# A hand-synchronised single-core kernel for LoRA-conditioned MoE feed-forward with a shared expert, split-float32r matmuls and rolled routed loops

A Trainium2 kernel in raw Bass, reviewed for correctness before it was run.

## The reference

~~~python
import numpy as np
import jax
import jax.numpy as jnp
def _softmax(x, axis=-1):
    return jax.nn.softmax(x, axis=axis)
def _gelu(x):
    return jax.nn.gelu(x, approximate=True)
def _silu(x):
    return jax.nn.silu(x)
def _sigmoid(x):
    return jax.nn.sigmoid(x)
def _layernorm(x, axis=-1, eps=1e-05):
    m = jnp.mean(x, axis=axis, keepdims=True)
    v = jnp.var(x, axis=axis, keepdims=True)
    return (x - m) / jnp.sqrt(v + eps)
def _scatter_add(tgt, idx, src, axis=0):
    return tgt.at[idx].add(src)
def _segment_sum(src, seg, n):
    return jax.ops.segment_sum(src, seg, n)
kernel_name = 'mk_adaln_ffn_d1_seqx_r8_8ae90f'
def setup_inputs(seed: int=0):
    np.random.seed(seed)
    _w = jnp.asarray
    def _rec_inputs():
        import jax
        import jax.numpy as jnp
        _rk = jax.random.key(seed)
        x = -7.109e-05 + 0.9999 * jax.random.normal(jax.random.fold_in(_rk, 1), (32, 32, 256), jnp.float32)
        _lenS = 32 - jax.random.randint(jax.random.fold_in(_rk, 7), (32,), 0, max(1, 32 // 4) + 1, jnp.int32)
        _lenS2 = 32 - jax.random.randint(jax.random.fold_in(_rk, 8), (32,), 0, max(1, 32 // 4) + 1, jnp.int32)
        itok_B_0_6 = jax.random.randint(jax.random.fold_in(_rk, 11), (32,), 0, 7, jnp.int32)
        return (x, itok_B_0_6)
    x, itok_B_0_6 = _rec_inputs()
    def _L0_cond_setup():
        import jax, jax.numpy as jnp
        import numpy as np
        B, T, D_IN, D_OUT = (16, 256, 256, 256)
        N_ADAPTERS, RANK = (8, 16)
        key = jax.random.key(seed)
        k_x, k_w, k_a, k_b, k_s, k_idx = jax.random.split(key, 6)
        x = jax.random.normal(k_x, (B, T, D_IN), dtype=jnp.float32)
        W = jax.random.normal(k_w, (D_OUT, D_IN), dtype=jnp.float32) * (1.0 / np.sqrt(D_IN))
        A = jax.random.normal(k_a, (N_ADAPTERS, RANK, D_IN), dtype=jnp.float32) * 0.02
        Bm = jax.random.normal(k_b, (N_ADAPTERS, D_OUT, RANK), dtype=jnp.float32) * 0.02
        scalings = jnp.ones((N_ADAPTERS,), dtype=jnp.float32)
        adapter_idx = jax.random.randint(k_idx, (B,), 0, N_ADAPTERS, dtype=jnp.int32)
        return {'x': x, 'W': W, 'A': A, 'Bm': Bm, 'scalings': scalings, 'adapter_idx': adapter_idx}
    _L0_cond_all = _L0_cond_setup()
    _L0_cond_in = {k: v for k, v in _L0_cond_all.items() if k in ('W', 'A', 'Bm', 'scalings')}
    del _L0_cond_all
    def _L0_ffn_setup():
        import jax, jax.numpy as jnp
        import numpy as np
        B, S, H = (2, 256, 256)
        E, K = (16, 4)
        I_MOE, I_SH = (176, 704)
        key = jax.random.key(seed)
        ks = jax.random.split(key, 9)
        def w(k, shape, fan_in):
            return jax.random.normal(k, shape, jnp.float32) * fan_in ** (-0.5)
        return {'hidden_states': jax.random.normal(ks[0], (B, S, H), jnp.float32), 'router_w': w(ks[1], (E, H), H), 'w_gate': w(ks[2], (E, H, I_MOE), H), 'w_up': w(ks[3], (E, H, I_MOE), H), 'w_down': w(ks[4], (E, I_MOE, H), I_MOE), 'sh_gate': w(ks[5], (H, I_SH), H), 'sh_up': w(ks[6], (H, I_SH), H), 'sh_down': w(ks[7], (I_SH, H), I_SH), 'sh_gate_w': w(ks[8], (H, 1), H)}
    _L0_ffn_all = _L0_ffn_setup()
    _L0_ffn_in = {k: v for k, v in _L0_ffn_all.items() if k in ('router_w', 'w_gate', 'w_up', 'w_down', 'sh_gate', 'sh_up', 'sh_down', 'sh_gate_w')}
    del _L0_ffn_all
    return {'x': x, 'itok_B_0_6': itok_B_0_6, 'L0_cond_W': _L0_cond_in['W'], 'L0_cond_A': _L0_cond_in['A'], 'L0_cond_Bm': _L0_cond_in['Bm'], 'L0_cond_scalings': _L0_cond_in['scalings'], 'L0_ffn_router_w': _L0_ffn_in['router_w'], 'L0_ffn_w_gate': _L0_ffn_in['w_gate'], 'L0_ffn_w_up': _L0_ffn_in['w_up'], 'L0_ffn_w_down': _L0_ffn_in['w_down'], 'L0_ffn_sh_gate': _L0_ffn_in['sh_gate'], 'L0_ffn_sh_up': _L0_ffn_in['sh_up'], 'L0_ffn_sh_down': _L0_ffn_in['sh_down'], 'L0_ffn_sh_gate_w': _L0_ffn_in['sh_gate_w']}
def reference(x, itok_B_0_6, L0_cond_W, L0_cond_A, L0_cond_Bm, L0_cond_scalings, L0_ffn_router_w, L0_ffn_w_gate, L0_ffn_w_up, L0_ffn_w_down, L0_ffn_sh_gate, L0_ffn_sh_up, L0_ffn_sh_down, L0_ffn_sh_gate_w):
    import jax
    import jax.numpy as jnp
    def _L0_cond_ref(x, W, A, Bm, scalings, adapter_idx):
        import jax, jax.numpy as jnp
        import numpy as np
        B, T, D_IN, D_OUT = (16, 256, 256, 256)
        N_ADAPTERS, RANK = (8, 16)
        H = jnp.einsum('btd,od->bto', x, W)
        A_b = A[adapter_idx]
        B_b = Bm[adapter_idx]
        s_b = scalings[adapter_idx]
        xa = jnp.einsum('btd,brd->btr', x, A_b)
        delta = jnp.einsum('btr,bor->bto', xa, B_b)
        delta = jax.lax.stop_gradient(delta * s_b[:, None, None])
        return H + delta
    def _L0_ffn_ref(hidden_states, router_w, w_gate, w_up, w_down, sh_gate, sh_up, sh_down, sh_gate_w):
        import jax, jax.numpy as jnp
        import numpy as np
        B, S, H = (2, 256, 256)
        E, K = (16, 4)
        I_MOE, I_SH = (176, 704)
        orig = hidden_states.shape
        h = hidden_states.reshape(-1, orig[-1])
        N = h.shape[0]
        logits = h @ router_w.T
        probs = jax.nn.softmax(logits.astype(jnp.float32), axis=-1)
        top_vals, top_idx = jax.lax.top_k(probs, K)
        top_vals = top_vals / jnp.maximum(top_vals.sum(-1, keepdims=True), 1e-09)
        top_vals = top_vals.astype(h.dtype)
        comb = jnp.zeros((N, E), h.dtype).at[jnp.arange(N)[:, None], top_idx].add(top_vals)
        g = jnp.einsum('nh,ehi->eni', h, w_gate)
        u = jnp.einsum('nh,ehi->eni', h, w_up)
        y = jnp.einsum('eni,eih->enh', jax.nn.silu(g) * u, w_down)
        routed = jnp.einsum('enh,ne->nh', y, comb)
        shared = jax.nn.silu(h @ sh_gate) * (h @ sh_up) @ sh_down
        sg = jax.nn.sigmoid(h @ sh_gate_w)
        return (routed + sg * shared).reshape(orig)
    x = x + _L0_ffn_ref(_L0_cond_ref(x, L0_cond_W, L0_cond_A, L0_cond_Bm, L0_cond_scalings, itok_B_0_6), L0_ffn_router_w, L0_ffn_w_gate, L0_ffn_w_up, L0_ffn_w_down, L0_ffn_sh_gate, L0_ffn_sh_up, L0_ffn_sh_down, L0_ffn_sh_gate_w)
    return x
_drawn_inputs = setup_inputs
def setup_inputs(seed=0):
    import zlib
    import numpy as np
    out = dict(_drawn_inputs(seed))
    spreads = {'L0_cond_scalings': (1.0, 0.6)}
    factors = {}
    for name, (base, spread) in spreads.items():
        noise = np.random.default_rng([zlib.crc32(name.encode()), seed]).standard_normal(out[name].shape)
        drawn = base * np.exp(spread * noise) if base else spread * noise
        out[name] = jnp.asarray(drawn.astype(out[name].dtype))
    for name, factor in factors.items():
        out[name] = (out[name] * factor).astype(out[name].dtype)
    return out
~~~

## The kernel

A first version; none has passed the check yet.

The kernel computes x plus a gated mixture-of-experts feed-forward over an adapter-conditioned projection. It keeps activations transposed in SBUF and splits every matmul operand into a float32r high part and a low remainder. Five full shared chunks, one half-width shared chunk that packs gate and up into one bank, and 22 routed chunks run through a two-slot pipeline over all five engines. Top-4 routing is done on the Vector engine, and the combine weights are replicated through a DRAM scratch into per-chunk broadcast tiles.

~~~python
from contextlib import ExitStack
import concourse.bass as bass
from concourse import mybir
F32 = mybir.dt.float32
F32R = mybir.dt.float32r
I32 = mybir.dt.int32
U32 = mybir.dt.uint32
ALU = mybir.AluOpType
ACT = mybir.ActivationFunctionType
AX_X = mybir.AxisListType.X
P = 128
HALF = 512
TOP_K = 4
def adaln_moe_ffn(nc, x, adapter_idx, cond_w, cond_a, cond_b, scalings, router_w, w_gate, w_up,
                  w_down, sh_gate, sh_up, sh_down, sh_gate_w, out):
    B, T, D = x.shape
    N = B * T
    NT = N // P
    KD = D // P
    NH = N // HALF
    TPH = HALF // P
    NA, RANK, _ = cond_a.shape
    E, _, I = w_gate.shape
    IS = sh_gate.shape[1]
    SF = IS // P
    SR = IS - SF * P
    RC = E * I // P
    FIRST_ROUTED = SF + 1
    CHUNKS = SF + 1 + RC
    GRAIN = 16
    REP = I // GRAIN
    LOADS = 2
    EL, CL = E // LOADS, RC // LOADS
    assert NA * RANK == P and 2 * SR == P and E * I == RC * P and NH == 2 and KD == 2
    assert I % GRAIN == 0 and RC % 2 == 0 and FIRST_ROUTED % 2 == 0 and EL * I == CL * P
    BH = B // NH
    x_tok = x.rearrange("b t d -> (b t) d").rearrange("(n p) d -> p n d", p=P)
    out_tok = out.rearrange("b t d -> (b t) d").rearrange("(n p) d -> p n d", p=P)
    comb_rows = nc.dram_tensor("comb_rows", [E * REP, N], F32, kind="Internal").ap()
    with ExitStack() as ctx:
        def sb(name, shape, dt=F32):
            return ctx.enter_context(nc.sbuf_tensor(name, shape, dt))
        def sem(name):
            return ctx.enter_context(nc.semaphore(name))
        x_sb = sb("x_sb", [P, NT, D])
        cond_w_sb = sb("cond_w_sb", [P, KD, D])
        cond_a_sb = sb("cond_a_sb", [P, D])
        cond_b_sb = sb("cond_b_sb", [P, KD, NA, RANK])
        router_sb = sb("router_sb", [E, D])
        shw_sb = sb("shw_sb", [P, KD, 1])
        idx_sb = sb("idx_sb", [P, B], I32)
        scale_sb = sb("scale_sb", [P, 1])
        shared_gu = sb("shared_gu", [P, 2, KD, IS])
        shared_d = sb("shared_d", [P, SF + 1, D])
        routed_gu = sb("routed_gu", [P, 2, KD, E * I])
        routed_d = sb("routed_d", [P, RC, D])
        ident = sb("ident", [P, P])
        xT_hi = sb("xT_hi", [P, KD, N], F32R)
        xT_lo = sb("xT_lo", [P, KD, N], F32R)
        condT_hi = sb("condT_hi", [P, 8, P], F32R)
        condT_lo = sb("condT_lo", [P, 8, P], F32R)
        xa = sb("xa", [P, HALF])
        xa_hi = sb("xa_hi", [P, HALF], F32R)
        xa_lo = sb("xa_lo", [P, HALF], F32R)
        part_i = sb("part_i", [P, 1], I32)
        part_a = sb("part_a", [P, 1], I32)
        adapter_of_part = sb("adapter_of_part", [P, 1])
        idx_f = sb("idx_f", [P, B])
        adapter_coef = sb("adapter_coef", [P, B])
        hT_hi = sb("hT_hi", [P, KD, N], F32R)
        hT_lo = sb("hT_lo", [P, KD, N], F32R)
        gates_w = sb("gates_w", [P, KD, P])
        gates_hi = sb("gates_hi", [P, KD, P], F32R)
        gates_lo = sb("gates_lo", [P, KD, P], F32R)
        logitsT = sb("logitsT", [E, N])
        sg = sb("sg", [P, N])
        mx = sb("mx", [P, NT])
        shifted = sb("shifted", [P, NT, E])
        expd = sb("expd", [P, NT, E])
        den = sb("den", [P, NT])
        rden = sb("rden", [P, NT])
        probs = sb("probs", [P, NT, E])
        top = sb("top", [P, NT, 8])
        top_i = sb("top_i", [P, NT, 8], U32)
        top_f = sb("top_f", [P, NT, 8])
        experts = sb("experts", [P, E])
        hit = sb("hit", [P, NT, E, TOP_K])
        picked = sb("picked", [P, NT, E])
        topsum = sb("topsum", [P, NT])
        rtop = sb("rtop", [P, NT])
        kept = sb("kept", [P, NT, E])
        comb = sb("comb", [P, NT, E])
        combT = sb("combT", [P, P])
        gu_hi = sb("gu_hi", [P, 2, 2, KD, P], F32R)
        gu_lo = sb("gu_lo", [P, 2, 2, KD, P], F32R)
        dn_hi = sb("dn_hi", [P, 2, D], F32R)
        dn_lo = sb("dn_lo", [P, 2, D], F32R)
        comb_bc = sb("comb_bc", [P, 2, N])
        silu = sb("silu", [P, 2, HALF])
        up = sb("up", [P, 2, HALF])
        inner = sb("inner", [P, 2, HALF])
        inner_hi = sb("inner_hi", [P, 2, HALF], F32R)
        inner_lo = sb("inner_lo", [P, 2, HALF], F32R)
        outT = comb_bc
        acc = [[ctx.enter_context(nc.psum_tensor(f"acc_{o}_{t}", [P, HALF], F32)) for t in range(NH)]
               for o in range(KD)]
        gate_ps = [ctx.enter_context(nc.psum_tensor(f"gate_ps{t}", [P, HALF], F32)) for t in range(NH)]
        up_ps = [ctx.enter_context(nc.psum_tensor(f"up_ps{t}", [P, HALF], F32)) for t in range(NH)]
        wT_ps, abT_ps = gate_ps[0], gate_ps[1]
        routerT_ps = up_ps[0]
        xa_ps = [up_ps[0], up_ps[1]]
        h_ps = acc
        gates_ps = [gate_ps[0], gate_ps[1]]
        tok_ps = up_ps[0]
        combT_ps = gate_ps[0]
        x_in = [sem(f"x_in{t}") for t in range(NH)]
        cond_in = sem("cond_in")
        small_in = sem("small_in")
        shared_in = sem("shared_in")
        routed_in = [sem(f"routed_in{q}") for q in range(LOADS)]
        ident_ready = sem("ident_ready")
        pool_step = sem("pool_step")
        coef_ready = sem("coef_ready")
        condT_ready = sem("condT_ready")
        routerT_ready = sem("routerT_ready")
        xT_ready = sem("xT_ready")
        cond_hi_done = sem("cond_hi_done")
        cond_lo_done = sem("cond_lo_done")
        x_hi_done = sem("x_hi_done")
        x_lo_done = sem("x_lo_done")
        gates_w_done = sem("gates_w_done")
        gates_hi_done = sem("gates_hi_done")
        gates_lo_done = sem("gates_lo_done")
        xa_ready = sem("xa_ready")
        xa_done = sem("xa_done")
        xa_hi_done = sem("xa_hi_done")
        xa_lo_done = sem("xa_lo_done")
        delta_read = sem("delta_read")
        h_ready = sem("h_ready")
        h_hi_done = sem("h_hi_done")
        h_lo_done = sem("h_lo_done")
        gates_ready = sem("gates_ready")
        logits_copied = sem("logits_copied")
        tanh_done = sem("tanh_done")
        sg_done = sem("sg_done")
        tok_ready = sem("tok_ready")
        shifted_done = sem("shifted_done")
        exp_done = sem("exp_done")
        dve_step = sem("dve_step")
        comb_done = sem("comb_done")
        combT_ready = sem("combT_ready")
        combT_copied = sem("combT_copied")
        rows_out = sem("rows_out")
        comb_in = [sem(f"comb_in{b}") for b in range(2)]
        wgu_hi_done = sem("wgu_hi_done")
        wgu_lo_done = sem("wgu_lo_done")
        wdn_hi_done = sem("wdn_hi_done")
        wdn_lo_done = sem("wdn_lo_done")
        gate_ready = sem("gate_ready")
        up_ready = sem("up_ready")
        silu_done = sem("silu_done")
        up_done = sem("up_done")
        inner_done = sem("inner_done")
        inner_hi_done = sem("inner_hi_done")
        inner_lo_done = sem("inner_lo_done")
        down_done = sem("down_done")
        accT_a = sem("accT_a")
        accT_v = sem("accT_v")
        outT_ready = sem("outT_ready")
        out_done = sem("out_done")
        stored = sem("stored")
        def unit_of(f, t):
            return f * NH + t
        def slot_of(f):
            return f % 2
        def shared_parts(f):
            s = slot_of(f)
            if f < SF:
                cols = slice(f * P, (f + 1) * P)
                gu = [(gu_lo[:, s, g, :, :], gu_hi[:, s, g, :, :], shared_gu[:, g, :, cols]) for g in range(2)]
                return gu, [(dn_lo[:, s, :], dn_hi[:, s, :], shared_d[:, f, :])]
            gu = [(gu_lo[:, s, 0, :, g * SR:(g + 1) * SR], gu_hi[:, s, 0, :, g * SR:(g + 1) * SR],
                   shared_gu[:, g, :, SF * P:IS]) for g in range(2)]
            return gu, [(dn_lo[0:SR, s, :], dn_hi[0:SR, s, :], shared_d[0:SR, SF, :])]
        def routed_parts(c, s):
            gu = [(gu_lo[:, s, g, :, :], gu_hi[:, s, g, :, :], routed_gu[:, g, :, bass.ds(c * P, P)])
                  for g in range(2)]
            return gu, [(dn_lo[:, s, :], dn_hi[:, s, :], routed_d[:, bass.ds(c, 1), :].rearrange("p c d -> p (c d)"))]
        block = ctx.enter_context(nc.Block())
        @block.sync
        def _(sp):
            for t in range(NH):
                tiles = slice(t * TPH, (t + 1) * TPH)
                sp.dma_start(x_sb[:, tiles, :], x_tok[:, tiles, :]).then_inc(x_in[t], 16)
            for g, w in enumerate((sh_gate, sh_up)):
                sp.dma_start(shared_gu[:, g, :, :], w.rearrange("(k p) i -> p k i", p=P)).then_inc(shared_in, 16)
            sp.dma_start(shared_d[:, 0:SF, :],
                         sh_down[0:SF * P, :].rearrange("(c p) d -> p c d", p=P)).then_inc(shared_in, 16)
            sp.dma_start(shared_d[0:SR, SF, :], sh_down[SF * P:IS, :]).then_inc(shared_in, 16)
            dn_rows = w_down.rearrange("e i d -> (e i) d").rearrange("(c p) d -> p c d", p=P)
            for q in range(LOADS):
                for g, w in enumerate((w_gate, w_up)):
                    for k in range(KD):
                        dst = routed_gu[:, g, k, q * EL * I:(q + 1) * EL * I].rearrange("p (e i) -> p e i", i=I)
                        src = w[q * EL:(q + 1) * EL, k * P:(k + 1) * P, :].rearrange("e p i -> p e i")
                        sp.dma_start(dst, src).then_inc(routed_in[q], 16)
                cs = slice(q * CL, (q + 1) * CL)
                sp.dma_start(routed_d[:, cs, :], dn_rows[:, cs, :]).then_inc(routed_in[q], 16)
            sp.wait_ge(combT_copied, 1)
            rows = comb_rows.rearrange("(e r) n -> e r n", r=REP)
            for n in range(NT):
                src = combT[n * E:(n + 1) * E, :].unsqueeze(1).to_broadcast([E, REP, P])
                sp.dma_start(rows[:, :, n * P:(n + 1) * P], src).then_inc(rows_out, 16)
            sp.wait_ge(rows_out, 16 * NT)
            def spread(c, pair, b):
                per = P // GRAIN
                src = comb_rows[bass.ds(c * per, per), :].unsqueeze(1).to_broadcast([per, GRAIN, N])
                sp.dma_start(comb_bc[:, b, :], src).then_inc(comb_in[b], 16)
            for b in range(2):
                spread(b, 0, b)
            with sp.Fori(1, RC // 2) as i:
                for b in range(2):
                    sp.wait_ge(up_done, (2 * i + b - 2 + FIRST_ROUTED) * NH + NH)
                    spread(2 * i + b, i, b)
            for t in range(NH):
                tiles = slice(t * TPH, (t + 1) * TPH)
                sp.wait_ge(out_done, 2 * (t + 1))
                sp.dma_start(out_tok[:, tiles, :], x_sb[:, tiles, :]).then_inc(stored, 16)
            sp.wait_ge(stored, 16 * NH)
        @block.gpsimd
        def _(pool):
            nc.gpsimd.memset(ident[:], 0.0).then_inc(pool_step, 1)
            pool.wait_ge(pool_step, 1)
            nc.gpsimd.affine_select(out=ident[:], in_=ident[:], compare_op=ALU.not_equal, fill=1.0, base=0,
                                    pattern=[[-1, P]], channel_multiplier=1).then_inc(ident_ready, 1)
            nc.gpsimd.memset(gates_w[:], 0.0).then_inc(gates_w_done, 1)
            nc.gpsimd.iota(part_i[:], pattern=[[0, 1]], base=0, channel_multiplier=1).then_inc(pool_step, 1)
            nc.gpsimd.iota(experts[:], pattern=[[1, E]], base=0, channel_multiplier=0,
                           allow_small_or_imprecise_dtypes=True).then_inc(pool_step, 1)
            def low_parts(f, s, gu, dn):
                pool.wait_ge(wgu_hi_done, f + 1)
                for dst, hi, raw in gu:
                    last = nc.gpsimd.tensor_tensor(dst, raw, hi.bitcast(F32), ALU.subtract)
                last.then_inc(wgu_lo_done, 1)
                pool.wait_ge(wdn_hi_done, f + 1)
                for dst, hi, raw in dn:
                    last = nc.gpsimd.tensor_tensor(dst, raw, hi.bitcast(F32), ALU.subtract)
                last.then_inc(wdn_lo_done, 1)
            for f in range(FIRST_ROUTED):
                low_parts(f, slot_of(f), *shared_parts(f))
            with pool.Fori(0, RC // 2) as i:
                for b in range(2):
                    low_parts(2 * i + (b + FIRST_ROUTED), b, *routed_parts(2 * i + b, b))
        @block.scalar
        def _(act):
            act.dma_start(cond_w_sb[:], cond_w.rearrange("(k p) d -> p k d", p=P)).then_inc(cond_in, 16)
            act.dma_start(cond_a_sb[:], cond_a.rearrange("a r d -> (a r) d")).then_inc(cond_in, 16)
            for k in range(KD):
                act.dma_start(cond_b_sb[:, k, :, :],
                              cond_b[:, k * P:(k + 1) * P, :].rearrange("a p r -> p a r")).then_inc(cond_in, 16)
            act.dma_start(router_sb[:], router_w).then_inc(cond_in, 16)
            act.dma_start(shw_sb[:], sh_gate_w.rearrange("(k p) o -> p k o", p=P),
                          allow_slow_non_contiguous=True).then_inc(small_in, 16)
            act.dma_start(idx_sb[:], adapter_idx.rearrange("(a b) -> a b", a=1).to_broadcast([P, B])).then_inc(small_in, 16)
            act.dma_start(scale_sb[:], scalings.rearrange("(a o) -> a o", o=1).unsqueeze(1)
                          .to_broadcast([NA, RANK, 1]), allow_slow_non_contiguous=True).then_inc(small_in, 16)
            for j, ps in enumerate((wT_ps, abT_ps)):
                act.wait_ge(condT_ready, j + 1)
                nc.scalar.activation(condT_hi[:, 4 * j:4 * j + 4, :].rearrange("p b c -> p (b c)"), ps[:, :],
                                     ACT.Copy).then_inc(cond_hi_done, 1)
            for t in range(NH):
                for k in range(KD):
                    act.wait_ge(xT_ready, t * KD + k + 1)
                    nc.scalar.activation(xT_hi[:, k, t * HALF:(t + 1) * HALF], acc[k][t][:, :],
                                         ACT.Copy).then_inc(x_hi_done, 1)
            act.wait_ge(gates_w_done, 3)
            nc.scalar.activation(gates_hi[:], gates_w[:], ACT.Copy).then_inc(gates_hi_done, 1)
            def high_parts(gu, dn):
                for _, dst, raw in gu:
                    last = nc.scalar.activation(dst, raw, ACT.Copy)
                last.then_inc(wgu_hi_done, 1)
                for _, dst, raw in dn:
                    last = nc.scalar.activation(dst, raw, ACT.Copy)
                last.then_inc(wdn_hi_done, 1)
            for t in range(NH):
                act.wait_ge(xa_done, t + 1)
                if t:
                    act.wait_ge(delta_read, t)
                nc.scalar.activation(xa_hi[:], xa[:], ACT.Copy).then_inc(xa_hi_done, 1)
                for o in range(KD):
                    act.wait_ge(h_ready, t * KD + o + 1)
                    nc.scalar.activation(hT_hi[:, o, t * HALF:(t + 1) * HALF], h_ps[o][t][:, :],
                                         ACT.Copy).then_inc(h_hi_done, 1)
            act.wait_ge(shared_in, 16 * 4)
            high_parts(*shared_parts(0))
            for t in range(NH):
                cols = slice(t * HALF, (t + 1) * HALF)
                act.wait_ge(gates_ready, t + 1)
                nc.scalar.activation(logitsT[:, cols], gates_ps[t][0:E, :], ACT.Copy).then_inc(logits_copied, 1)
                for q in range(2):
                    last = nc.scalar.activation(sg[q * 64:(q + 1) * 64, cols], gates_ps[t][64:P, :],
                                                ACT.Tanh, scale=0.5)
                last.then_inc(tanh_done, 1)
            act.wait_ge(shifted_done, 1)
            nc.scalar.activation(expd[:], shifted[:], ACT.Exp).then_inc(exp_done, 1)
            def gate_half(f, t, rows=P):
                n = unit_of(f, t)
                act.wait_ge(gate_ready, n + 1)
                if not (isinstance(n, int) and n < NH):
                    act.wait_ge(inner_done, n - (NH - 1))
                nc.scalar.activation(silu[0:rows, t, :], gate_ps[t][0:rows, :], ACT.Silu).then_inc(silu_done, 1)
            def high_half(f, t, rows=P):
                n = unit_of(f, t)
                act.wait_ge(inner_done, n + 1)
                if not (isinstance(n, int) and n < NH):
                    act.wait_ge(down_done, n - (NH - 1))
                nc.scalar.activation(inner_hi[0:rows, t, :], inner[0:rows, t, :],
                                     ACT.Copy).then_inc(inner_hi_done, 1)
            def chunk(f, parts, rows=P):
                gate_half(f, 0, rows)
                high_half(f, 0, rows)
                if parts:
                    gu, dn = parts
                    first = isinstance(f, int) and f == 0
                    if not first:
                        act.wait_ge(up_ready, unit_of(f, 0))
                    for _, dst, raw in gu:
                        last = nc.scalar.activation(dst, raw, ACT.Copy)
                    last.then_inc(wgu_hi_done, 1)
                gate_half(f, 1, rows)
                if parts:
                    if not first:
                        act.wait_ge(down_done, unit_of(f, 0))
                    for _, dst, raw in dn:
                        last = nc.scalar.activation(dst, raw, ACT.Copy)
                    last.then_inc(wdn_hi_done, 1)
                high_half(f, 1, rows)
            for f in range(FIRST_ROUTED):
                if f + 1 == FIRST_ROUTED:
                    act.wait_ge(routed_in[0], 16 * (2 * KD + 1))
                nxt = shared_parts(f + 1) if f + 1 < FIRST_ROUTED else routed_parts(0, slot_of(f + 1))
                chunk(f, nxt, P if f < SF else SR)
            def pair(i, more=True):
                for b in range(2):
                    chunk(2 * i + (b + FIRST_ROUTED),
                          routed_parts(2 * i + (b + 1), 1 - b) if more or b == 0 else None)
            with act.Fori(0, CL // 2) as i:
                pair(i)
            for q in range(1, LOADS):
                act.wait_ge(routed_in[q], 16 * (2 * KD + 1))
            with act.Fori(CL // 2, RC // 2 - 1) as i:
                pair(i)
            pair(RC // 2 - 1, more=False)
            for t in range(NH):
                act.wait_ge(down_done, unit_of(CHUNKS - 1, t) + 1)
                nc.scalar.activation(outT[:, 0, t * HALF:(t + 1) * HALF], acc[0][t][:, :],
                                     ACT.Copy).then_inc(accT_a, 1)
        @block.vector
        def _(dve):
            steps = [0]
            def step(ins):
                steps[0] += 1
                ins.then_inc(dve_step, 1)
                dve.wait_ge(dve_step, steps[0])
            dve.wait_ge(small_in, 16 * 3)
            dve.wait_ge(pool_step, 3)
            step(nc.vector.tensor_single_scalar(part_a[:], part_i[:], RANK.bit_length() - 1, ALU.arith_shift_right))
            step(nc.vector.tensor_copy(adapter_of_part[:], part_a[:]))
            step(nc.vector.tensor_copy(idx_f[:], idx_sb[:]))
            step(nc.vector.tensor_scalar(adapter_coef[:], idx_f[:], adapter_of_part[:, 0:1], scale_sb[:, 0:1],
                                         ALU.is_equal, ALU.mult))
            for j, ps in enumerate((wT_ps, abT_ps)):
                dve.wait_ge(cond_hi_done, j + 1)
                blocks = slice(4 * j, 4 * j + 4)
                nc.vector.tensor_tensor(condT_lo[:, blocks, :].rearrange("p b c -> p (b c)"), ps[:, :],
                                        condT_hi[:, blocks, :].rearrange("p b c -> p (b c)").bitcast(F32),
                                        ALU.subtract).then_inc(cond_lo_done, 1)
            dve.wait_ge(routerT_ready, 1)
            dve.wait_ge(gates_w_done, 1)
            nc.vector.tensor_copy(gates_w[:, :, 0:E],
                                  routerT_ps[:, 0:KD * E].rearrange("p (k e) -> p k e", e=E)).then_inc(gates_w_done, 1)
            nc.vector.tensor_copy(gates_w[:, :, 64:P], shw_sb[:].to_broadcast([P, KD, 64])).then_inc(gates_w_done, 1)
            for t in range(NH):
                for k in range(KD):
                    cols = slice(t * HALF, (t + 1) * HALF)
                    dve.wait_ge(x_hi_done, t * KD + k + 1)
                    nc.vector.tensor_tensor(xT_lo[:, k, cols], acc[k][t][:, :], xT_hi[:, k, cols].bitcast(F32),
                                            ALU.subtract).then_inc(x_lo_done, 1)
            dve.wait_ge(gates_hi_done, 1)
            nc.vector.tensor_tensor(gates_lo[:], gates_w[:], gates_hi[:].bitcast(F32),
                                    ALU.subtract).then_inc(gates_lo_done, 1)
            for t in range(NH):
                dve.wait_ge(xa_ready, t + 1)
                if t:
                    dve.wait_ge(xa_lo_done, t)
                    dve.wait_ge(xa_hi_done, t)
                nc.vector.tensor_tensor(
                    xa[:].rearrange("p (b t) -> p b t", t=T), xa_ps[t][:, :].rearrange("p (b t) -> p b t", t=T),
                    adapter_coef[:, t * BH:(t + 1) * BH].unsqueeze(2).to_broadcast([P, BH, T]),
                    ALU.mult).then_inc(xa_done, 1)
                dve.wait_ge(xa_hi_done, t + 1)
                nc.vector.tensor_tensor(xa_lo[:], xa[:], xa_hi[:].bitcast(F32), ALU.subtract).then_inc(xa_lo_done, 1)
                for o in range(KD):
                    cols = slice(t * HALF, (t + 1) * HALF)
                    dve.wait_ge(h_hi_done, t * KD + o + 1)
                    nc.vector.tensor_tensor(hT_lo[:, o, cols], h_ps[o][t][:, :], hT_hi[:, o, cols].bitcast(F32),
                                            ALU.subtract).then_inc(h_lo_done, 1)
            def over_experts(v):
                return v[:].unsqueeze(2).to_broadcast([P, NT, E])
            tok = tok_ps[:, 0:NT * E].rearrange("p (n e) -> p n e", e=E)
            dve.wait_ge(tok_ready, 1)
            step(nc.vector.tensor_reduce(mx[:], tok, AX_X, ALU.max))
            nc.vector.tensor_tensor(shifted[:], tok, over_experts(mx), ALU.subtract).then_inc(shifted_done, 1)
            dve.wait_ge(tanh_done, NH)
            nc.vector.tensor_scalar(sg[:], sg[:], 0.5, 0.5, ALU.mult, ALU.add).then_inc(sg_done, 1)
            dve.wait_ge(exp_done, 1)
            step(nc.vector.tensor_reduce(den[:], expd[:], AX_X, ALU.add))
            step(nc.vector.reciprocal(rden[:], den[:]))
            step(nc.vector.tensor_tensor(probs[:], expd[:], over_experts(rden), ALU.mult))
            dve.wait_ge(sg_done, 1)
            def unit(f, t, weight, rows=P, up_rows=None):
                n = unit_of(f, t)
                static = isinstance(n, int)
                up_src = up_ps[t][0:rows, :] if up_rows is None else gate_ps[t][up_rows, :]
                dve.wait_ge(up_ready, n + 1)
                if not (static and n < NH):
                    dve.wait_ge(inner_done, n - (NH - 1))
                nc.vector.tensor_tensor(up[0:rows, t, :], up_src, weight, ALU.mult).then_inc(up_done, 1)
                dve.wait_ge(up_done, n + 1)
                dve.wait_ge(silu_done, n + 1)
                if not (static and n < NH):
                    dve.wait_ge(inner_hi_done, n - (NH - 1))
                    dve.wait_ge(inner_lo_done, n - (NH - 1))
                nc.vector.tensor_tensor(inner[0:rows, t, :], up[0:rows, t, :], silu[0:rows, t, :],
                                        ALU.mult).then_inc(inner_done, 1)
                dve.wait_ge(inner_hi_done, n + 1)
                nc.vector.tensor_tensor(inner_lo[0:rows, t, :], inner[0:rows, t, :],
                                        inner_hi[0:rows, t, :].bitcast(F32),
                                        ALU.subtract).then_inc(inner_lo_done, 1)
            def choose():
                for n in range(NT):
                    last = nc.vector.max(top[:, n, :], probs[:, n, :])
                step(last)
                for n in range(NT):
                    last = nc.vector.max_index(top_i[:, n, :], top[:, n, :], probs[:, n, :])
                step(last)
            def weigh():
                step(nc.vector.tensor_copy(top_f[:], top_i[:]))
                step(nc.vector.tensor_tensor(
                    hit[:], experts[:].unsqueeze(1).unsqueeze(3).to_broadcast([P, NT, E, TOP_K]),
                    top_f[:, :, 0:TOP_K].unsqueeze(2).to_broadcast([P, NT, E, TOP_K]), ALU.is_equal))
                step(nc.vector.tensor_reduce(picked[:], hit[:], AX_X, ALU.add))
                step(nc.vector.tensor_reduce(topsum[:], top[:, :, 0:TOP_K], AX_X, ALU.add))
                step(nc.vector.tensor_scalar(topsum[:], topsum[:], 1e-9, None, ALU.max))
                step(nc.vector.reciprocal(rtop[:], topsum[:]))
                step(nc.vector.tensor_tensor(kept[:], picked[:], probs[:], ALU.mult))
                nc.vector.tensor_tensor(comb[:], kept[:], over_experts(rtop), ALU.mult).then_inc(comb_done, 1)
            for f in range(FIRST_ROUTED):
                for t in range(NH):
                    cols = slice(t * HALF, (t + 1) * HALF)
                    if f < SF:
                        unit(f, t, sg[:, cols])
                    else:
                        unit(f, t, sg[0:SR, cols], SR, slice(SR, 2 * SR))
                    if (f, t) == (0, 0):
                        choose()
                    if (f, t) == (0, 1):
                        weigh()
                    if (f, t) == (1, 1):
                        dve.wait_ge(combT_ready, 1)
                        nc.vector.tensor_copy(combT[:], combT_ps[:, 0:P]).then_inc(combT_copied, 1)
            def pair(i):
                for b in range(2):
                    dve.wait_ge(comb_in[b], (i + 1) * 16)
                    for t in range(NH):
                        unit(2 * i + (b + FIRST_ROUTED), t, comb_bc[:, b, t * HALF:(t + 1) * HALF])
            with dve.Fori(0, RC // 2) as i:
                pair(i)
            for t in range(NH):
                dve.wait_ge(down_done, unit_of(CHUNKS - 1, t) + 1)
                nc.vector.tensor_copy(outT[:, 1, t * HALF:(t + 1) * HALF], acc[1][t][:, :]).then_inc(accT_v, 1)
            for t in range(NH):
                for q, ps in enumerate((gate_ps[t], up_ps[t])):
                    tiles = slice(t * TPH + 2 * q, t * TPH + 2 * q + 2)
                    dve.wait_ge(outT_ready, 2 * t + q + 1)
                    nc.vector.tensor_tensor(x_sb[:, tiles, :].rearrange("p n d -> p (n d)"), ps[:, :],
                                            x_sb[:, tiles, :].rearrange("p n d -> p (n d)"),
                                            ALU.add).then_inc(out_done, 1)
        @block.tensor
        def _(pe):
            def product(dst, pairs, first=True, last=True):
                terms = []
                for w_hi, w_lo, m_hi, m_lo in pairs:
                    terms += [(w_hi, m_hi), (w_hi, m_lo), (w_lo, m_hi)]
                for j, (w, m) in enumerate(terms):
                    mm = nc.tensor.matmul(dst, w, m, start=first and j == 0, stop=last and j == len(terms) - 1)
                return mm
            pe.wait_ge(ident_ready, 1)
            pe.wait_ge(cond_in, 16 * (3 + KD))
            for k in range(KD):
                for o in range(KD):
                    mm = nc.tensor.transpose(wT_ps[:, (KD * k + o) * P:(KD * k + o + 1) * P],
                                             cond_w_sb[:, o, k * P:(k + 1) * P], ident[:])
            mm.then_inc(condT_ready, 1)
            for k in range(KD):
                nc.tensor.transpose(abT_ps[:, k * P:(k + 1) * P], cond_a_sb[:, k * P:(k + 1) * P], ident[:])
            for o in range(KD):
                mm = nc.tensor.transpose(abT_ps[:, (KD + o) * P:(KD + o + 1) * P],
                                         cond_b_sb[:, o, :, :].rearrange("p a r -> p (a r)"), ident[:])
            mm.then_inc(condT_ready, 1)
            for k in range(KD):
                mm = nc.tensor.transpose(routerT_ps[:, k * E:(k + 1) * E], router_sb[:, k * P:(k + 1) * P],
                                         ident[0:E, 0:E])
            mm.then_inc(routerT_ready, 1)
            for t in range(NH):
                pe.wait_ge(x_in[t], 16)
                for k in range(KD):
                    for j in range(TPH):
                        mm = nc.tensor.transpose(acc[k][t][:, j * P:(j + 1) * P],
                                                 x_sb[:, t * TPH + j, k * P:(k + 1) * P], ident[:])
                    mm.then_inc(xT_ready, 1)
            def w_block(k, o):
                return condT_hi[:, KD * k + o, :], condT_lo[:, KD * k + o, :]
            def a_block(k):
                return condT_hi[:, 4 + k, :], condT_lo[:, 4 + k, :]
            def b_block(o):
                return condT_hi[:, 4 + KD + o, :], condT_lo[:, 4 + KD + o, :]
            pe.wait_ge(cond_lo_done, 2)
            pe.wait_ge(gates_w_done, 3)
            for t in range(NH):
                cols = slice(t * HALF, (t + 1) * HALF)
                pe.wait_ge(x_lo_done, (t + 1) * KD)
                product(xa_ps[t][:, :], [(*a_block(k), xT_hi[:, k, cols], xT_lo[:, k, cols])
                                         for k in range(KD)]).then_inc(xa_ready, 1)
                for o in range(KD):
                    product(h_ps[o][t][:, :], [(*w_block(k, o), xT_hi[:, k, cols], xT_lo[:, k, cols])
                                               for k in range(KD)], last=False)
                pe.wait_ge(xa_lo_done, t + 1)
                for o in range(KD):
                    mm = product(h_ps[o][t][:, :], [(*b_block(o), xa_hi[:], xa_lo[:])], first=False)
                    mm.then_inc(h_ready, 1)
                nc.tensor.nop().then_inc(delta_read, 1)
            pe.wait_ge(gates_lo_done, 1)
            for t in range(NH):
                cols = slice(t * HALF, (t + 1) * HALF)
                pe.wait_ge(h_lo_done, (t + 1) * KD)
                product(gates_ps[t][:, :], [(gates_hi[:, k, :], gates_lo[:, k, :], hT_hi[:, k, cols], hT_lo[:, k, cols])
                                            for k in range(KD)]).then_inc(gates_ready, 1)
            pe.wait_ge(logits_copied, NH)
            pe.wait_ge(xa_done, NH)
            for n in range(NT):
                mm = nc.tensor.transpose(tok_ps[:, n * E:(n + 1) * E], logitsT[:, n * P:(n + 1) * P],
                                         ident[0:E, 0:E])
            mm.then_inc(tok_ready, 1)
            pe.wait_ge(tanh_done, NH)
            def gate_up(f, t, s, short=False, after_short=False):
                n = unit_of(f, t)
                fresh = isinstance(n, int) and n < NH
                cols = slice(t * HALF, (t + 1) * HALF)
                if t == 0:
                    pe.wait_ge(wgu_lo_done, f + 1)
                def operands(g):
                    return [(gu_hi[:, s, g, k, :], gu_lo[:, s, g, k, :], hT_hi[:, k, cols], hT_lo[:, k, cols])
                            for k in range(KD)]
                if not fresh:
                    pe.wait_ge(silu_done, n - (NH - 1))
                if after_short:
                    pe.wait_ge(up_done, n - (NH - 1))
                mm = product(gate_ps[t][:, :], operands(0)).then_inc(gate_ready, 1)
                if short:
                    nc.tensor.nop().then_inc(up_ready, 1)
                    return
                if fresh:
                    pe.wait_ge(shifted_done, 1)
                else:
                    pe.wait_ge(up_done, n - (NH - 1))
                product(up_ps[t][:, :], operands(1)).then_inc(up_ready, 1)
            def down(f, t, s, first=False, last=False, rows=P):
                n = unit_of(f, t)
                if t == 0:
                    pe.wait_ge(wdn_lo_done, f + 1)
                pe.wait_ge(inner_lo_done, n + 1)
                for o in range(KD):
                    w = slice(o * P, (o + 1) * P)
                    mm = product(acc[o][t][:, :], [(dn_hi[0:rows, s, w], dn_lo[0:rows, s, w],
                                                    inner_hi[0:rows, t, :], inner_lo[0:rows, t, :])],
                                 first=first, last=last)
                mm.then_inc(down_done, 1)
            for f in range(FIRST_ROUTED):
                short = f == SF
                if f == 2:
                    pe.wait_ge(comb_done, 1)
                    pe.wait_ge(silu_done, unit_of(f, 0) - (NH - 1))
                    nc.tensor.transpose(combT_ps[:, 0:P], comb[:].rearrange("p n e -> p (n e)"),
                                        ident[:]).then_inc(combT_ready, 1)
                    pe.wait_ge(combT_copied, 1)
                for t in range(NH):
                    gate_up(f, t, slot_of(f), short)
                    if t:
                        down(f, 0, slot_of(f), first=f == 0, rows=SR if short else P)
                    elif f:
                        down(f - 1, 1, slot_of(f - 1), first=f == 1)
            def pair(i, after_short=False, last=False):
                for b in range(2):
                    f = 2 * i + (b + FIRST_ROUTED)
                    gate_up(f, 0, b, after_short=after_short and b == 0)
                    down(f - 1, 1, 1 - b, rows=SR if after_short and b == 0 else P)
                    gate_up(f, 1, b, after_short=after_short and b == 0)
                    down(f, 0, b, last=last and b == 1)
            pair(0, after_short=True)
            with pe.Fori(1, RC // 2 - 1) as i:
                pair(i)
            pair(RC // 2 - 1, last=True)
            down(CHUNKS - 1, 1, 1, last=True)
            for t in range(NH):
                pe.wait_ge(accT_a, t + 1)
                pe.wait_ge(accT_v, t + 1)
                pe.wait_ge(up_done, unit_of(CHUNKS - 1, t) + 1)
                pe.wait_ge(silu_done, unit_of(CHUNKS - 1, t) + 1)
                for q, ps in enumerate((gate_ps[t], up_ps[t])):
                    for j in range(2):
                        n = t * TPH + 2 * q + j
                        for k in range(KD):
                            mm = nc.tensor.transpose(ps[:, (j * KD + k) * P:(j * KD + k + 1) * P],
                                                     outT[:, k, n * P:(n + 1) * P], ident[:])
                    mm.then_inc(outT_ready, 1)
_INS = ['x', 'itok_B_0_6', 'L0_cond_W', 'L0_cond_A', 'L0_cond_Bm', 'L0_cond_scalings', 'L0_ffn_router_w',
        'L0_ffn_w_gate', 'L0_ffn_w_up', 'L0_ffn_w_down', 'L0_ffn_sh_gate', 'L0_ffn_sh_up', 'L0_ffn_sh_down',
        'L0_ffn_sh_gate_w']
def kernel(**inputs):
    import numpy as _np
    import concourse.bacc as _bacc
    from concourse import mybir as _mybir
    from concourse.bass_utils import run_bass_kernel_spmd as _run
    nc = _bacc.Bacc("TRN2", target_bir_lowering=False, num_devices=1)
    arrays, args = {}, []
    for name in _INS:
        a = _np.ascontiguousarray(inputs[name])
        arrays[f"in_{name}_dram"] = a
        args.append(nc.dram_tensor(f"in_{name}_dram", a.shape, _mybir.dt.from_np(a.dtype), kind="ExternalInput").ap())
    out = nc.dram_tensor("out_0_dram", inputs["x"].shape, _mybir.dt.float32, kind="ExternalOutput").ap()
    adaln_moe_ffn(nc, *args, out)
    r = _run(nc, [arrays], core_ids=[0])
    return r.results[0]["out_0_dram"]
~~~

## The check

The check is the build for the chip, then a run in the instruction-level simulator with its race detector on. The run must end, and the outputs must be finite and agree with the reference within bounds. The ways it can end:

A. it passes
B. a data race: two accesses to the same memory (SBUF, PSUM or DRAM) that nothing orders, a PSUM bank conflict among them
C. a semaphore race: a wait that different increments can meet, or an increment or clear that is not ordered with a wait and can change what the wait sees
D. deadlock or hang: instructions wait on each other for ever, whether the build finds the cycle, the simulator stops, or the run times out
E. NaN or inf turns up in an output or on the way
F. wrong values: finite, but they differ from the reference by more than the check allows
G. a read of memory that was never written or still holds another tile's data, or an access out of bounds
H. the build refuses the kernel: no space, an operand or instruction that the hardware rules do not allow, or a check of the builder such as low-precision accumulation
I. the chip stops the program with an error

## The review, before the run

Sizes: N=1024, SF=5, SR=64, RC=22, FIRST_ROUTED=6, CHUNKS=28, so there are 56 units.

**Space.** The SBUF tensors sum to about 205,200 bytes per partition, below roughly 208 KiB. PSUM uses exactly eight banks. About 60 semaphores are used.

**Weight slots.** ACT rewrites `gu_hi` for chunk f after `act.wait_ge(up_ready, unit_of(f, 0))`, evaluated in chunk f-1. That is 2(f-1) increments, so both units of f-2 have been read. `dn_hi` is guarded the same way by `down_done`. Pool's low parts follow through `wgu_hi_done` and `wdn_hi_done`. Safe.

**Activation slots.** `silu`, `up` and `inner` are reused after counts of n-1, which covers unit n-2. `inner_lo` is protected through `inner_hi_done`, because ACT first waits `down_done`. Safe.

**Banks.** `routerT_ps`, `xa_ps` and `tok_ps` share `up_ps[0]`; `gates_w_done` 3, `xa_done` 2 and `shifted_done` 1 separate them. `combT_ps` waits `silu_done` 3 and is released by `combT_copied`. `acc` passes from x transposes to h to the accumulator through `x_lo_done` and `h_lo_done`. Start flags fall only on chunk 0 and stop flags only on chunk 27.

**Broadcast tiles.** `spread` for pair i waits for (2i+b-2+6)*2+2 of `up_done`, the last reader of that buffer. `comb_in[b]` has one transfer in flight. The row index h//16 matches E*REP = 176 rows. `outT` reuses `comb_bc` only after `down_done` 55 and 56.

**DMA counts.** `cond_in` 80, `small_in` 48, `shared_in` 64, `routed_in` 80 and `rows_out` 128 all match their waits. The sources of `scale_sb` and `comb_bc` are 3-D against 2-D destinations with equal element counts. Whether the builder accepts that is a smaller doubt.

**Deadlock.** At f=2 PE waits `combT_copied`. DVE reaches that copy after unit 3, which needs `up_ready` 4, `down_done` 2 and `gate_ready` 4 from PE, all already issued. The routed order closes as well.

**Same-engine reads on DVE.** Every one goes through `step`, through DVE's own wait on `up_done` or `sg_done`, or through a round trip via ACT.

**Values.** Adapter masking, transposes, top-4 renormalisation and the tanh form of sigmoid agree with the reference. The split products drop only low times low. No unwritten rows are read, since the short chunk uses `0:SR` throughout.

**The half-width chunk (f=5, units 10 and 11).** Both gate and up land in `gate_ps[t]`. The final matmul increments `gate_ready`, and then the code does `nc.tensor.nop().then_inc(up_ready, 1)`. DVE takes its operand from `gate_ps[t][up_rows, :]` and waits only `up_ready` n+1. It does not wait `gate_ready` before that read.

The Trainium skill, "PSUM — Partial Sum Buffer", says a nop is handled by the sequencer. Its increment can fire once earlier matmuls are dispatched, before they complete. If the detector models this, nothing orders the six gate matmuls of unit 10 with the DVE read of partitions 64 to 127. The later `silu_done` wait comes after that read.

The same nop also mixes with matmul increments on `up_ready`. Before unit 10's nop, PE has waited `inner_lo_done` 9, `silu_done` 9 and `wgu_lo_done` 6. None of these proves that unit 9's up matmul finished, so the wait for 10 could be met by the wrong increment.

The other nop, on `delta_read`, is harmless. ACT has already waited `h_ready` 2, which sits on a matmul.

In this chunk ACT reads partitions 0 to 63 of the bank while DVE reads 64 to 127. These are different quadrants, which the same page allows. PE's rewrite waits both `silu_done` and `up_done` through `after_short`. A checker working on whole banks would object here too.

The place that deserves the least trust is the `short` branch of `gate_up` together with the `up_rows` read in `unit`. If PE nops are treated as completing in engine order, the kernel has a good chance.

Chances: A 31%, B 34%, C 14%, D 3%, E 1%, F 3%, G 2%, H 11%, I 1%.

Forecast: B.

## The result

The version failed with a semaphore race.

~~~text
SemaphoreRace: DVE (I-795) waits for semaphore $147 up_ready >= 10, which can be met by PE (I-1231) (incremented it to 10) and also by PE (I-1248) (incremented it to 11): on hardware the wait may pass after either.
~~~

## The repair

A later version passed the same check. Against the failing version:

~~~diff
--- before.py
+++ after.py
@@ -135,7 +135,6 @@
         xa_done = sem("xa_done")
         xa_hi_done = sem("xa_hi_done")
         xa_lo_done = sem("xa_lo_done")
-        delta_read = sem("delta_read")
         h_ready = sem("h_ready")
         h_hi_done = sem("h_hi_done")
         h_lo_done = sem("h_lo_done")
@@ -285,7 +284,7 @@
             for t in range(NH):
                 act.wait_ge(xa_done, t + 1)
                 if t:
-                    act.wait_ge(delta_read, t)
+                    act.wait_ge(h_ready, t * KD)
                 nc.scalar.activation(xa_hi[:], xa[:], ACT.Copy).then_inc(xa_hi_done, 1)
                 for o in range(KD):
                     act.wait_ge(h_ready, t * KD + o + 1)
@@ -305,7 +304,7 @@
             nc.scalar.activation(expd[:], shifted[:], ACT.Exp).then_inc(exp_done, 1)
             def gate_half(f, t, rows=P):
                 n = unit_of(f, t)
-                act.wait_ge(gate_ready, n + 1)
+                act.wait_ge(gate_ready if rows == P else up_ready, n + 1)
                 if not (isinstance(n, int) and n < NH):
                     act.wait_ge(inner_done, n - (NH - 1))
                 nc.scalar.activation(silu[0:rows, t, :], gate_ps[t][0:rows, :], ACT.Silu).then_inc(silu_done, 1)
@@ -488,12 +487,14 @@
                                             ALU.add).then_inc(out_done, 1)
         @block.tensor
         def _(pe):
-            def product(dst, pairs, first=True, last=True):
+            def product(dst, pairs, first=True, last=True, begun=None):
                 terms = []
                 for w_hi, w_lo, m_hi, m_lo in pairs:
                     terms += [(w_hi, m_hi), (w_hi, m_lo), (w_lo, m_hi)]
                 for j, (w, m) in enumerate(terms):
                     mm = nc.tensor.matmul(dst, w, m, start=first and j == 0, stop=last and j == len(terms) - 1)
+                    if j == 0 and begun is not None:
+                        mm.then_inc(begun, 1)
                 return mm
             pe.wait_ge(ident_ready, 1)
             pe.wait_ge(cond_in, 16 * (3 + KD))
@@ -539,7 +540,6 @@
                 for o in range(KD):
                     mm = product(h_ps[o][t][:, :], [(*b_block(o), xa_hi[:], xa_lo[:])], first=False)
                     mm.then_inc(h_ready, 1)
-                nc.tensor.nop().then_inc(delta_read, 1)
             pe.wait_ge(gates_lo_done, 1)
             for t in range(NH):
                 cols = slice(t * HALF, (t + 1) * HALF)
@@ -566,10 +566,10 @@
                     pe.wait_ge(silu_done, n - (NH - 1))
                 if after_short:
                     pe.wait_ge(up_done, n - (NH - 1))
-                mm = product(gate_ps[t][:, :], operands(0)).then_inc(gate_ready, 1)
                 if short:
-                    nc.tensor.nop().then_inc(up_ready, 1)
+                    product(gate_ps[t][:, :], operands(0), begun=gate_ready).then_inc(up_ready, 1)
                     return
+                product(gate_ps[t][:, :], operands(0)).then_inc(gate_ready, 1)
                 if fresh:
                     pe.wait_ge(shifted_done, 1)
                 else:
~~~

## Which parts matter

Each of these was run through the same check:

- only the part of the repair at lines 288 to 288 (from `act.wait_ge(delta_read, t)`) of the failing version: failed with a semaphore race, as before
- only the part of the repair at lines 308 to 308 (from `act.wait_ge(gate_ready, n + 1)`) of the failing version: failed with a semaphore race, as before
- only the part of the repair at lines 491 to 491 (from `def product(dst, pairs, first=True, last=True):`) of the failing version: failed with a semaphore race, as before
- the repair without its part at lines 138 to 138 (from `delta_read = sem("delta_read")`) of the failing version: passed the check
- the repair without its part at lines 308 to 308 (from `act.wait_ge(gate_ready, n + 1)`) of the failing version: failed with a data race ("PsumBankConflict: PSUM bank conflict (core 0): Activation READ(gate_ps0) and the earlier PE WRITE(gate_ps0) both use PSUM bank 4, partitions 0-31, and nothing orders them: the earlier instruction is PE instruction #275 and engine Activation is only synchronized with PE instructions through #270. Two engines may not access one 2048-byte PSUM bank within the same 32-partition quadrant at the same time, reads included and whether or not their bytes overlap (here partitions 0-127 on PE and 0-63 on Activation): the bank is one single-ported RAM per partition ")
- the repair without its part at lines 497 to 497 (from `return mm`) of the failing version: deadlocked ("DeadlockException: Deadlock detected! / simulate(): machine quiescent with 17 timeline(s) still parked — deadlock: /   core 0 I-1308: parked on DeviceAcquire { device: Engine { engine: PE, component: WAIT_STAGE }, role: OTHER, parts: DeviceParts { mask: 65535, mode: 0 } }")

## Why

**The fault.** `up_ready` is meant to count finished units: `dve.wait_ge(up_ready, n + 1)` takes the value n+1 as proof that unit n's up product is in PSUM. For units 0 to 9 the increment sits on the last up matmul. For the half-width chunk, units 10 and 11, it sits on a different kind of instruction: `nc.tensor.nop().then_inc(up_ready, 1)`.

**The message.** A wait for 10 on DVE is unit 9 (f=4, t=1). Unit 9's up product is the tenth increment, I-1231. Counting on in PE's code:

- `down(4, 0)` has two waits and six matmuls.
- `gate_up(5, 0)` has two waits and six matmuls.
- The nop is next, the 17th instruction, I-1248.

The four waits are `wdn_lo_done` 5, `inner_lo_done` 9, `wgu_lo_done` 6 and `silu_done` 9. The two activation waits reach no further than unit 8. ACT releases the sixth gate/up weight set after `up_ready` 8, which is unit 7. So nothing before the nop proves unit 9's up product complete. If the nop's increment lands while that matmul is in flight, it raises the count from 9 to 10 and DVE's wait passes on it.

**What the repair does.** In the short chunk `up_ready` moves to the last gate matmul. Every `up_ready` increment now rides on a matmul, and matmuls complete in program order. This is a cure: the value 10 again means unit 9 is complete. It also makes the short chunk's own wait, 11 or 12, mean that all six gate matmuls are done, which the nop never promised.

One matmul then carries `up_ready`, so `gate_ready` moves to the first of the six through `begun`. The runs show the supporting parts are needed:

- Without the line that increments `begun`, the kernel deadlocked. `gate_ready` is then two short. In PE's code `down(6, 0)` stands before the gate matmul of unit 14. PE waits at `down(6, 0)` for `inner_lo_done` 13, which needs ACT's silu of unit 12. ACT waits for `gate_ready` 13, which only unit 14's gate matmul would supply. Counted on through the repaired PE code, where the short chunk's nops are gone, from I-1231 less the two removed `delta_read` nops, the parked I-1308 is the first matmul of that `down`.
- Without the change in `gate_half`, there was a PSUM bank conflict. `gate_ready` then marks only the first of six matmuls. The tool's #270 and #275 are five apart, which fits first and last.

The part at 308 alone, the part at 491 alone and the part at 288 alone each left the semaphore race.

**What is unrelated.** Putting back the `delta_read` declaration still passed. By the code, the whole `delta_read` change is beside the fault: ACT has already waited `h_ready` 2 before that point, so both the old and the new wait are redundant. The repair without its part at 288, and the repair with the `delta_read` nop left in, were not run. Of the repair's parts, the smallest set that cures by reading is 308, 491, 497 and the hunk in `gate_up` (not run as a set).

**Not settled.** No run shows whether the failing version would also have reported DVE's read of `gate_ps[t][up_rows, :]` as a data race once the semaphore race was gone.

## On a chip

Harm on a chip is possible: the Trainium skill's page "PSUM — Partial Sum Buffer" says a nop's increment can fire once earlier matmuls are dispatched, before they complete. DVE could then read `up_ps[1]` for unit 9, or `gate_ps[t]` in the short chunk, while PE still writes it; the same page says such overlap raises a collision error and mostly returns wrong data to the reader. No run on a chip is shown.

## The review in hindsight

The review named the cause and the exact wait, but chose B and gave C only 14%. It wrote that none of PE's waits "proves that unit 9's up matmul finished, so the wait for 10 could be met by the wrong increment", which agrees with the tool's message.

The step that went wrong was ranking. It led with the read of `gate_ps[t][up_rows, :]` and introduced the counter as an afterthought: "The same nop also mixes with matmul increments". It did not ask which of the two comes first. The code answers that: the ambiguous wait for 10 belongs to unit 9, and the doubtful PSUM read belongs to unit 10, after DVE's wait for 11. DVE reaches the semaphore fault first.

The hedge that "A checker working on whole banks would object here too" did not come into play. The conflict text in the runs limits the rule to one bank within one 32-partition quadrant, and the passing repair still has ACT and DVE reading different halves of that bank.

## What to carry to other kernels

When a counting semaphore gets its increments from both matmuls and nops of one engine, check at each nop that an earlier wait or an explicit drain proves the previous matmul increment has landed; otherwise a wait for n can be met by increment n+1. Put the increment on the last matmul of the product, since a nop does not by itself signal completion. When an increment moves from a product's last matmul to its first, move every reader that needs the whole product to a semaphore that the last matmul raises, and keep the number of increments unchanged for later waits. Where one cause yields two faults, compare which wait or access comes first in the waiting engine's code.
